# A change to a kernel

A Trainium2 kernel in raw Bass. Each change is traced through the code before it is run; then its result is given, and at the end why.

## The inputs

From the reference program:

~~~python
kernel_name = 'mk_recurrent_d1_jaxref_r4_ec451e'
_drawn_inputs = setup_inputs
def setup_inputs(seed: int=0):
    np.random.seed(seed)
    _w = jnp.asarray
    def _L0_attn_setup():
        import jax, jax.numpy as jnp
        import numpy as np
        B, S, D = (4, 512, 256)
        key = jax.random.key(seed)
        kx, kq, kk, kv = jax.random.split(key, 4)
        bound = float(np.sqrt(6.0 / (D + D)))
        return {'x': jax.random.normal(kx, (B, S, D), dtype=jnp.float32), 'WQ': jax.random.uniform(kq, (D, D), jnp.float32, -bound, bound), 'WK': jax.random.uniform(kk, (D, D), jnp.float32, -bound, bound), 'WV': jax.random.uniform(kv, (D, D), jnp.float32, -bound, bound)}
    _L0_attn_in = _L0_attn_setup()
    def _L0_ffn_setup():
        import jax, jax.numpy as jnp
        import numpy as np
        E = 8
        G = 4
        LG = 2
        TOPK = 2
        ROUTE_SCALE = 1.0
        def _grouped_mm(x, w, counts):
            counts = counts.astype(jnp.int32)
            if hasattr(jax.lax, 'ragged_dot'):
                return jax.lax.ragged_dot(x, w, counts)
            offs = jnp.cumsum(counts)
            eid = jnp.searchsorted(offs, jnp.arange(x.shape[0]), side='right')
            oh = jax.nn.one_hot(eid, w.shape[0], dtype=x.dtype)
            return jnp.einsum('nd,ne,edh->nh', x, oh, w)
        key = jax.random.key(seed)
        ks = jax.random.split(key, 8)
        bs, slen, dim, hid, shid = (2, 512, 256, 128, 256)
        std = 0.02
        return {'x': jax.random.normal(ks[0], (bs, slen, dim), jnp.float32), 'w_gate': jax.random.normal(ks[1], (E, dim), jnp.float32) * std, 'w1': jax.random.normal(ks[2], (E, dim, hid), jnp.float32) * std, 'w2': jax.random.normal(ks[3], (E, hid, dim), jnp.float32) * std, 'w3': jax.random.normal(ks[4], (E, dim, hid), jnp.float32) * std, 'sw1': jax.random.normal(ks[5], (shid, dim), jnp.float32) * std, 'sw2': jax.random.normal(ks[6], (dim, shid), jnp.float32) * std, 'sw3': jax.random.normal(ks[7], (shid, dim), jnp.float32) * std, 'expert_bias': jnp.zeros((E,), jnp.float32)}
    _L0_ffn_in = _L0_ffn_setup()
    _d = {'L0_attn_x': _L0_attn_in['x'], 'L0_attn_WQ': _L0_attn_in['WQ'], 'L0_attn_WK': _L0_attn_in['WK'], 'L0_attn_WV': _L0_attn_in['WV'], 'L0_ffn_w_gate': _L0_ffn_in['w_gate'], 'L0_ffn_w1': _L0_ffn_in['w1'], 'L0_ffn_w2': _L0_ffn_in['w2'], 'L0_ffn_w3': _L0_ffn_in['w3'], 'L0_ffn_sw1': _L0_ffn_in['sw1'], 'L0_ffn_sw2': _L0_ffn_in['sw2'], 'L0_ffn_sw3': _L0_ffn_in['sw3'], 'L0_ffn_expert_bias': _L0_ffn_in['expert_bias']}
    _x0 = _d['L0_attn_x']
    _d['L0_attn_x'] = jax.random.normal(jax.random.fold_in(jax.random.key(seed), 1), (8, 512, 256), dtype=_x0.dtype)
    del _x0
    return _d
def setup_inputs(seed=0):
    import zlib
    import numpy as np
    out = dict(_drawn_inputs(seed))
    spreads = {'L0_ffn_expert_bias': (0.0, 0.8)}
    factors = {'L0_attn_WQ': 8.0,
     'L0_attn_WK': 8.0,
     'L0_attn_WV': 8.0,
     'L0_ffn_w_gate': 8.0,
     'L0_ffn_w1': 8.0,
     'L0_ffn_w2': 8.0,
     'L0_ffn_w3': 8.0,
     'L0_ffn_sw1': 8.0,
     'L0_ffn_sw2': 8.0,
     'L0_ffn_sw3': 8.0}
    for name, (base, spread) in spreads.items():
        noise = np.random.default_rng([zlib.crc32(name.encode()), seed]).standard_normal(out[name].shape)
        drawn = base * np.exp(spread * noise) if base else spread * noise
        out[name] = jnp.asarray(drawn.astype(out[name].dtype))
    for name, factor in factors.items():
        out[name] = (out[name] * factor).astype(out[name].dtype)
    return out
~~~

## The kernel

This version passes the check below. Parts that the changes do not touch are left out, as marked.

~~~python
from contextlib import ExitStack
import concourse.bass as bass
import concourse.mybir as mybir
F32 = mybir.dt.float32
F32R = mybir.dt.float32r
BF16 = mybir.dt.bfloat16
ALU = mybir.AluOpType
ACT = mybir.ActivationFunctionType
AX = mybir.AxisListType
P = 128
EPS = 1e-5
MASKED = -3.0e38
DROPPED = 1.0e38
def build(nc, x, WQ, WK, WV, w_gate, w1, w2, w3, sw1, sw2, sw3, expert_bias, out):
    B, S, D = x.shape
    E, _, H = w1.shape
    T = S // P
    C = D // P
    NT = B * T
    NTOK = B * S
    VG = D + E
    K = 2
    NR = NT * K
    RB = NR // B
    RG = RB // 2
    PAIRS = E * E
    G = 4
    assert S == 512 and D == 256 and H == P and E == 8 and PAIRS == 64 and RG == 4
    with ExitStack() as ctx:
        def sb(name, shape, dt=F32):
            return ctx.enter_context(nc.sbuf_tensor(name, shape, dt))
        def sem(name):
            return ctx.enter_context(nc.semaphore(name))
        bank = [ctx.enter_context(nc.psum_tensor(f"bank{i}", [P, 512], F32)) for i in range(8)]
# ... lines 35 to 43 left out
        before = sb("before", [P, G, G])
# ... lines 45 to 57 left out
        w13 = sb("w13", [P, 2, E, C, H])
# ... lines 59 to 63 left out
        x_ring = sb("x_ring", [P, 2, T, D])
# ... lines 65 to 75 left out
        XT, VV, QT, PT = 2 * C * S, 2 * 2 * T * VG, 2 * C * S, 2 * 2 * S
# ... lines 77 to 80 left out
        SW, HT, SS, OH, PO = 2 * 3 * C * D, 2 * C * S, 2 * RG * 2 * H, RG * P, 2 * RG * PAIRS
        assert SW + HT + SS + 2 * OH + PO + P <= XT + VV + QT + PT
        part_end = [0]
        def part(n):
            part_end[0] += n
            return arena[:, part_end[0] - n:part_end[0]]
# ... lines 87 to 93 left out
        A_T = sb("A_T", [P, P], F32R)
        B_T = sb("B_T", [P, PAIRS])
# ... lines 96 to 99 left out
        gate = w13_flat[:, 2 * C * S:3 * C * S].rearrange("p (t d) -> p t d", t=T)
# ... lines 101 to 107 left out
        A_dram = nc.dram_tensor("A_table", [PAIRS, H], F32).ap()
# ... lines 109 to 113 left out
        RT = NT * E
        ra, rb, rc, rs = [raw_flat[:, n * RT:(n + 1) * RT].rearrange("p (t e) -> p t e", e=E) for n in range(4)]
        scratch_end = [4 * RT]
        def scratch(n):
            scratch_end[0] += n
            return raw_flat[:, scratch_end[0] - n:scratch_end[0]]
# ... lines 120 to 127 left out
        at_least = sb("at_least", [P, NT, K, E], BF16)
        ends = sb("ends", [P, E])
        at_or_past = raw_flat[:, 0:NR * (E - 1)].rearrange("p (r e) -> p r e", e=E - 1)
        g_of = raw_flat[:, 2 * RT:2 * RT + NR]
        sum_w, pair_out = raw_flat[:, 0:H], raw_flat[:, H:H + PAIRS]
        names = """x0_half0 x0_half1 w_loaded x_loaded out_stored0 out_stored1 last_stored experts_loaded
            const_part const_ready wq_turned wq_ready wk_ready m_summed m_hi_ready m_ready wvg_hi wvg_ready gate_turned
            stats_part stats_done rstd_part rstd_done centered xn0_tiles xn_done x_turned x_hi x_lo
            v_summed v_hi v_lo logits_kept q_summed q_hi q_lo scores_done max_done exp_done
            p_turned pT_hi pT_lo pv_done inv_done attn_kept
            sw_turned sw_hi sw_ready xn8_ready tables_summed b_kept a_split a_turned a_ready
            route logits_max shifted route_exp inv_sum scored counted rows_ready
            h1_done h3_done h_silu_done h_mult_done h_hi h_lo o_done gate_done gated summed0 summed1
            bc_done one_hot_done gathered rows_silu rows_hi rows_lo pair_one_hot_done accumulated0 accumulated1
            inv_part wqk_loaded sum_ready sum_turned pairs_ready last_tile_done last_gate_done last_gated last_added a_rows_kept a_stored ids_ready rows_in0 rows_in1 last_summed bias_loaded""".split()
        s = {n: sem(n) for n in names}
        x_v = x.rearrange("b (t p) d -> b p t d", p=P)
        out_v = out.rearrange("b (t p) d -> b p t d", p=P)
        block = ctx.enter_context(nc.Block())
        LOOP1 = B - 2
        LAST_PIECES = (slice(0, 2), slice(2, 3), slice(3, 4))
        WARM_UP = 18
        ROUTE = 20
        ROUTED = 2 + ROUTE * B
        def sequence(i):
            return 0 if i == B - 1 else i + 1
        @block.sync
        def _(sp):
            def load_x(b, slot_b):
                sp.dma_start(x_ring[:, slot_b % 2, :, :], x_v[b, :, :, :]).then_inc(s["x_loaded"], 16)
            for half in range(2):
                t2 = slice(2 * half, 2 * half + 2)
                sp.dma_start(x_ring[:, 0, t2, :], x_v[0, :, t2, :]).then_inc(s[f"x0_half{half}"], 16)
            for n, w in enumerate((WQ, WK)):
                sp.dma_start(raw_qkv[:, n, :, :], w.rearrange("(c p) k -> p c k", p=P)).then_inc(s["wqk_loaded"], 16)
            sp.dma_start(raw_qkv[:, 2, :, :], WV.rearrange("(c p) k -> p c k", p=P)).then_inc(s["w_loaded"], 16)
            sp.dma_start(raw_gate[:, :], w_gate).then_inc(s["w_loaded"], 16)
            sp.dma_start(bias_bc[:, :], expert_bias.unsqueeze(0).to_broadcast([P, E])).then_inc(s["bias_loaded"], 16)
            load_x(1, 1)
            def step(b):
                sp.wait_ge(s["xn_done"], b + 1)
                sp.wait_ge(s["x_loaded"], 16 * b + 16)
                load_x(b + 2, b)
            step(0)
            for n, w in enumerate((sw1, sw3, sw2)):
                sp.dma_start(raw_sw[:, n, :, :], w.rearrange("(c p) k -> p c k", p=P)).then_inc(s["experts_loaded"], 16)
            for n, w in enumerate((w1, w3)):
                sp.dma_start(w13[:, n, :, :, :], w.rearrange("e (c p) h -> p e c h", p=P)).then_inc(s["experts_loaded"], 16)
            sp.dma_start(w2_sb[:, :, :], w2.rearrange("e h d -> h e d")).then_inc(s["experts_loaded"], 16)
            for b in range(1, LOOP1):
                step(b)
            def store(i):
                sp.wait_ge(s[f"summed{i % 2}"], 16 * (i // 2 + 1))
                sp.dma_start(out_v[sequence(i), :, :, :], x_ring[:, i % 2, :, :]).then_inc(s[f"out_stored{i % 2}"], 16)
            sp.wait_ge(s["a_rows_kept"], 1)
            sp.dma_start(A_dram, A_rows[:, :]).then_inc(s["a_stored"], 16)
            for i in range(B - 2):
                store(i)
            sp.wait_ge(s["out_stored1"], 16 * (B // 2 - 1))
            load_x(sequence(B - 1), B - 1)
            store(B - 2)
            for n in (1, 0, 2):
                tiles = LAST_PIECES[n]
                if n == 0:
                    sp.wait_ge(s["last_added"], 1)
                else:
                    sp.wait_ge(s["last_summed"], n)
                sp.dma_start(out_v[0, :, tiles, :], x_ring[:, (B - 1) % 2, tiles, :]).then_inc(s["last_stored"], 16)
            sp.wait_ge(s["out_stored0"], 16 * (B // 2))
            sp.wait_ge(s["last_stored"], 16 * len(LAST_PIECES))
        @block.gpsimd
        def _(pool):
            def made(ins):
                ins.then_inc(s["const_part"], 1)
            made(nc.gpsimd.memset(ident[:, :], 0.0))
            made(nc.gpsimd.memset(causal_bf[:, :], 0.0))
            made(nc.gpsimd.memset(before[:, :, :], 1.0))
            made(nc.gpsimd.memset(neg_half[:, :], -0.5))
            made(nc.gpsimd.memset(eps[:, :], EPS))
            made(nc.gpsimd.memset(zero_bf[:, :], 0.0))
            made(nc.gpsimd.memset(ones_bf[:, :], 1.0))
            pool.wait_ge(s["const_part"], 7)
            made(nc.gpsimd.affine_select(out=ident[:, :], in_=ident[:, :], compare_op=ALU.not_equal, fill=1.0, base=0,
                                         pattern=[[-1, P]], channel_multiplier=1))
            made(nc.gpsimd.affine_select(out=causal_bf[:, :], in_=causal_bf[:, :], compare_op=ALU.is_ge, fill=MASKED,
                                         base=0, pattern=[[-1, P]], channel_multiplier=1))
            made(nc.gpsimd.affine_select(out=before[:, :, :], in_=before[:, :, :], compare_op=ALU.is_ge, fill=0.0, base=-1,
                                         pattern=[[1, G], [-1, G]], channel_multiplier=0))
            pool.wait_ge(s["const_part"], 10)
            nc.gpsimd.tensor_copy(ident_bf[:, :], ident[:, :]).then_inc(s["const_ready"], 1)
            def rstd_of(b):
                pool.wait_ge(s["stats_done"], b + 1)
                nc.gpsimd.tensor_tensor(var_eps[:, :], mv[:, :, 1], eps[:, :], ALU.add).then_inc(s["rstd_part"], 1)
                pool.wait_ge(s["rstd_part"], b + 1)
                if b > 0:
                    pool.wait_ge(s["xn_done"], b)
                nc.gpsimd.tensor_tensor(rstd[:, :], var_eps[:, :], neg_half[:, :], ALU.pow).then_inc(s["rstd_done"], 1)
            def normalise(n, half):
                t2 = slice(2 * half, 2 * half + 2)
                if half == 0:
                    pool.wait_ge(s["x_turned"], C * n)
                nc.gpsimd.tensor_tensor(xn[:, t2, :], x_ring[:, n % 2, t2, :], mv[:, t2, 0:1].to_broadcast([P, 2, D]),
                                        ALU.subtract).then_inc(s["centered"], 1)
                pool.wait_ge(s["centered"], 2 * n - 3 + half)
                ins = nc.gpsimd.tensor_tensor(xn[:, t2, :], xn[:, t2, :], rstd[:, t2].unsqueeze(2).to_broadcast([P, 2, D]),
                                              ALU.mult)
                if half == 1:
                    ins.then_inc(s["xn_done"], 1)
            def iota(dst, pattern, base, mult):
                nc.gpsimd.iota(dst, pattern=pattern, base=base, channel_multiplier=mult,
                               allow_small_or_imprecise_dtypes=True).then_inc(s["const_ready"], 1)
# ... lines 239 to 244 left out
            def keep_logits(b):
                pool.wait_ge(s["v_lo"], T * (b + 1))
                nc.gpsimd.tensor_tensor(logits[:, bass.ds(b * T, T), :], v_ring[:, b % 2, 0, :, D:VG].bitcast(F32),
                                        v_ring[:, b % 2, 1, :, D:VG].bitcast(F32), ALU.add).then_inc(s["logits_kept"], 1)
            def shift_logits(b):
                tiles = bass.ds(b * T, T)
                pool.wait_ge(s["logits_max"], b + 1)
                nc.gpsimd.tensor_tensor(ra[:, tiles, :], logits[:, tiles, :], l_max[:, tiles].unsqueeze(2).to_broadcast([P, T, E]),
                                        ALU.subtract).then_inc(s["shifted"], 1)
            def score(b):
                tiles = bass.ds(b * T, T)
                pool.wait_ge(s["inv_sum"], b + 1)
                nc.gpsimd.tensor_tensor(rc[:, tiles, :], rb[:, tiles, :], l_inv[:, tiles].unsqueeze(2).to_broadcast([P, T, E]),
                                        ALU.mult).then_inc(s["scored"], 1)
                pool.wait_ge(s["scored"], 3 * b + 1)
                nc.gpsimd.tensor_tensor(rs[:, tiles, :], rc[:, tiles, :], bias_bc[:, :].unsqueeze(1).to_broadcast([P, T, E]),
                                        ALU.add).then_inc(s["scored"], 1)
                pool.wait_ge(s["scored"], 3 * b + 2)
                both = rs[:, tiles, :].rearrange("p t (g u) -> p t g u", u=2)
                nc.gpsimd.tensor_tensor(gs[:, tiles, :], both[:, :, :, 0], both[:, :, :, 1], ALU.add).then_inc(s["scored"], 1)
            rstd_of(1)
            keep_logits(0)
            pool.wait_ge(s["bias_loaded"], 16)
            for b in range(0, LOOP1):
                shift_logits(b)
                rstd_of(b + 2)
                normalise(b + 2, 0)
                normalise(b + 2, 1)
                score(b)
                keep_logits(b + 1)
            shift_logits(B - 2)
            score(B - 2)
            keep_logits(B - 1)
            shift_logits(B - 1)
            score(B - 1)
            def add_x(i):
                pool.wait_ge(s["gated"], 2 * (i + 1))
                pool.dma_start(x_ring[:, i % 2, :, :], x_v[sequence(i), :, :, :], accum_op=ALU.add).then_inc(s[f"summed{i % 2}"], 16)
            def fetch_rows(i, g):
                if i > 1:
                    pool.wait_ge(s["rows_silu"], RB * (i - 1) + RG * (g + 1))
                for j in range(RG):
                    r = i * RB + g * RG + j
                    pool.indirect_dma_start(fetched[:, g, j, :], None, A_dram,
                                            bass.IndirectOffsetOnAxis(pair_ids[:, r:r + 1], 0)).then_inc(s[f"rows_in{g}"], 16)
            pool.wait_ge(s["x_turned"], C * B)
            pool.wait_ge(s["a_stored"], 16)
            pool.wait_ge(s["ids_ready"], 1)
            fetch_rows(1, 0)
            fetch_rows(1, 1)
            for i in range(B - 1):
                if i + 2 < B:
                    fetch_rows(i + 2, 0)
                    fetch_rows(i + 2, 1)
                add_x(i)
            pool.wait_ge(s["x_loaded"], 16 * B)
            pool.wait_ge(s["last_gated"], 1)
            slot = x_ring[:, (B - 1) % 2, LAST_PIECES[0], :]
            nc.gpsimd.tensor_tensor(slot, slot, gate[:, LAST_PIECES[0], :], ALU.add).then_inc(s["last_added"], 1)
        @block.tensor
        def _(pe):
            def mm(dst, lhsT, rhs, start, stop, **kw):
                return nc.tensor.matmul(dst, lhsT, rhs, start=start, stop=stop, skip_group_check=True, **kw)
            def split_products(dst, terms, onto=False):
                last = len(terms) - 1
                for n, (lh, ll, rh, rl) in enumerate(terms):
                    mm(dst, lh, rh, n == 0 and not onto, False)
                    mm(dst, lh, rl, False, False)
                    ins = mm(dst, ll, rh, False, n == last)
                return ins
# ... lines 315 to 331 left out
            def turn_x0():
                for t in range(T):
                    if t < T - 1:
                        pe.wait_ge(s["xn0_tiles"], t + 1)
                    else:
                        pe.wait_ge(s["xn_done"], 1)
                    for c in range(C):
                        ins = nc.tensor.transpose(x_bank[c][:, t * P:(t + 1) * P], xn[:, t, c * P:(c + 1) * P], ident[:, :])
                        if t == T - 1:
                            ins.then_inc(s["x_turned"], 1)
            def turn_x(b, c):
                pe.wait_ge(s["xn_done"], b + 1)
                if b > 0:
                    pe.wait_ge(s["q_lo"], C * b)
                for t in range(T):
                    ins = nc.tensor.transpose(x_bank[c][:, t * P:(t + 1) * P], xn[:, t, c * P:(c + 1) * P], ident[:, :])
                ins.then_inc(s["x_turned"], 1)
            def values(b, t):
                tok = slice(t * P, (t + 1) * P)
                dst = v_bank
                if b == 0:
                    dst = first_v_banks[t]
                else:
                    pe.wait_ge(s["v_lo"], T * b + t)
                if t == 0:
                    pe.wait_ge(s["x_lo"], C * (b + 1))
                split_products(dst[:, 0:VG], [(xT_hi_all[:, b, c, tok], xT_lo_all[:, b, c, tok], WVG_hi[:, c, :], WVG_lo[:, c, :])
                                              for c in range(C)]).then_inc(s["v_summed"], 1)
            def queries(b, ec):
                pe.wait_ge(s["x_lo"], C * (b + 1))
                e = slice(ec * P, (ec + 1) * P)
                split_products(x_bank[ec][:, :], [(M_hi[:, c, e], M_lo[:, c, e], xT_hi_all[:, b, c, :], xT_lo_all[:, b, c, :])
                                                  for c in range(C)]).then_inc(s["q_summed"], 1)
            def scores(b, i):
                if i == 0:
                    pe.wait_ge(s["q_lo"], C * (b + 1))
                if i >= 2 or b > 0:
                    pe.wait_ge(s["exp_done"], T * b + i - 1)
                n = (i + 1) * P
                tok = slice(i * P, n)
                dst = sc_bank[i % 2][:, 0:n]
                split_products(dst, [(qT[:, 0, c, tok], qT[:, 1, c, tok], xT_hi_all[:, b, c, 0:n], xT_lo_all[:, b, c, 0:n])
                                     for c in range(C)])
                mm(sc_bank[i % 2][:, i * P:n], ident_bf[:, :], causal_bf[:, :], False, True).then_inc(s["scores_done"], 1)
            def turn_probs(b, i):
                pe.wait_ge(s["exp_done"], T * b + i + 1)
                if i >= 2 or b > 0:
                    pe.wait_ge(s["pT_lo"], T * b + i - 1)
                for j in range(i + 1):
                    ins = nc.tensor.transpose(pt_bank[i % 2][:, j * P:(j + 1) * P], probs[:, i % 2, j * P:(j + 1) * P], ident[:, :])
                ins.then_inc(s["p_turned"], 1)
            def weigh(b, i):
                pe.wait_ge(s["pT_lo"], T * b + i + 1)
                if i > 0 or b > 0:
                    pe.wait_ge(s["attn_kept"], T * b + i)
                split_products(pv_bank[:, 0:D], [(pT[:, i % 2, 0, j * P:(j + 1) * P], pT[:, i % 2, 1, j * P:(j + 1) * P],
                                                  v_ring[:, b % 2, 0, j, 0:D], v_ring[:, b % 2, 1, j, 0:D])
                                                 for j in range(i + 1)]).then_inc(s["pv_done"], 1)
# ... lines 390 to 405 left out
            def step(b):
                p = b + 1
                scores(b, 0)
                turn_x(p, 0)
                scores(b, 1)
                turn_x(p, 1)
                turn_probs(b, 0)
                scores(b, 2)
                scores(b, 3)
                turn_probs(b, 1)
                values(p, 0)
                weigh(b, 0)
                queries(p, 0)
                turn_probs(b, 2)
                values(p, 1)
                queries(p, 1)
                weigh(b, 1)
                values(p, 2)
                turn_probs(b, 3)
                weigh(b, 2)
                values(p, 3)
                weigh(b, 3)
# ... lines 428 to 433 left out
            def turn_sw(n):
                if n == 0:
                    pe.wait_ge(s["experts_loaded"], 16 * 6)
                pe.wait_ge(*((s["q_lo"], C * B) if n < 2 else (s["v_lo"], T * B)))
                for kc in range(C):
                    for dc in range(C):
                        ins = nc.tensor.transpose(sw_bank[n][:, kc * D + dc * P:kc * D + (dc + 1) * P],
                                                  raw_sw[:, n, dc, kc * P:(kc + 1) * P], ident[:, :])
                ins.then_inc(s["sw_turned"], 1)
            table_bank = [x_bank[0], x_bank[1]]
            def table(n, quarter):
                pe.wait_ge(s["xn8_ready"], 1)
                pe.wait_ge(s["sw_ready"], 1 + n)
                for g in range(quarter * E // 4, (quarter + 1) * E // 4):
                    for c in range(C):
                        ins = mm(table_bank[n][:, g * 8:(g + 1) * 8], w13[:, n, g, c, :], xn8[:, c, :],
                                 c == 0, c == C - 1)
                ins.then_inc(s["tables_summed"], 1)
# ... lines 452 to 471 left out
            def hidden(i, hc, w, dst, done):
                b = sequence(i)
                if i > 0:
                    pe.wait_ge(s["h_mult_done"], C * i + hc - (C - 1))
                hid = slice(hc * P, (hc + 1) * P)
                split_products(dst[hc][:, :], [(swT[:, 0, w, c, hid], swT[:, 1, w, c, hid], xT_hi_all[:, b, c, :], xT_lo_all[:, b, c, :])
                                               for c in range(C)]).then_inc(s[done], 1)
            def routed_out():
                mm(o_bank[:, 0:D], zero_bf[:, 0:P], zero_bf[:, :], True, False)
                pe.wait_ge(s["pairs_ready"], 1)
                for g in range(E):
                    mm(o_bank[0:8, 0:D], pair_out[:, g * 8:(g + 1) * 8], w2_sb[:, g, :], False, False)
            def out_tile(t, dst, onto=False):
                tok = slice(t * P, (t + 1) * P)
                return split_products(dst, [(hT[:, 0, c, tok], hT[:, 1, c, tok], swT[:, 0, 2, c, :], swT[:, 1, 2, c, :])
                                            for c in range(C)], onto=onto)
            def shared_out(i, half):
                if half == 0:
                    pe.wait_ge(s["h_lo"], C * (i + 1))
                if half == 1 or 0 < i < B - 1:
                    pe.wait_ge(s["gate_done"], 2 * i + half)
                for u in range(2):
                    ins = out_tile(2 * half + u, o_bank[:, u * D:(u + 1) * D], onto=i == B - 1 and u == 0)
                ins.then_inc(s["o_done"], 1)
            def spread_pairs(i, g):
                if g == 1:
                    pe.wait_ge(s["one_hot_done"], 1)
                for j in range(RG):
                    r = g * RG + j
                    ins = mm(bc_bank[:, j * P:(j + 1) * P], pair_rows[:, bass.ds(i * RB + r, 1)].to_broadcast([P, P]), ident_bf[:, :], True, True)
                ins.then_inc(s["bc_done"], 1)
            def gather(i, g):
                pe.wait_ge(s["one_hot_done"], 2 * i + g + 1)
                if g == 1:
                    pe.wait_ge(s["rows_silu"], RG)
                for j in range(RG):
                    ins = mm(g_bank[:, j * H:(j + 1) * H], one_hot_T[:, g, j * P:(j + 1) * P], A_stack, True, True)
                ins.then_inc(s["gathered"], 1)
            def accumulate(i, g):
                pe.wait_ge(s["rows_lo"], 2 * i + g + 1)
                pe.wait_ge(s["pair_one_hot_done"], 2 * i + g + 1)
                for j in range(RG):
                    ins = mm(acc_bank[0:PAIRS, 0:2 * H], pair_one_hot[:, g, j, :],
                             silu_split[:, g, j, :, :].rearrange("p h d -> p (h d)"), False, True)
                ins.then_inc(s[f"accumulated{g}"], 1)
# ... lines 517 to 544 left out
            def step2(i):
                hidden(i, 0, 0, h1_bank, "h1_done")
                hidden(i, 0, 1, h3_bank, "h3_done")
                shared_out(i - 1, 0)
                accumulate(i - 1, 0)
                hidden(i, 1, 0, h1_bank, "h1_done")
                shared_out(i - 1, 1)
                hidden(i, 1, 1, h3_bank, "h3_done")
                accumulate(i - 1, 1)
# ... lines 554 to 567 left out
            nc.tensor.transpose(bc_bank[:, 0:PAIRS], sum_w[0:PAIRS, :], ident[0:PAIRS, 0:PAIRS]).then_inc(s["sum_turned"], 1)
            pe.wait_ge(s["gate_done"], 2 * i)
            routed_out()
            shared_out(i, 0)
            pe.wait_ge(s["rows_silu"], RB * B)
            for t, dst in ((2, g_bank), (3, bc_bank)):
                out_tile(t, dst[:, 0:D]).then_inc(s["last_tile_done"], 1)
        @block.scalar
        def _(act):
            sc_bank, pt_bank, pv_bank, v_bank, x_bank = bank[0:2], bank[2:4], bank[4], bank[5], bank[6:8]
            first_v_banks = [bank[5], bank[4], bank[2], bank[3]]
            def copy(dst, src, scale=1.0):
                return nc.scalar.activation(dst, src, ACT.Copy, scale=scale)
            def x_high(b, c):
                act.wait_ge(s["x_turned"], C * b + c + 1)
                copy(xT_hi_all[:, b, c, :], x_bank[c][:, :]).then_inc(s["x_hi"], 1)
            def v_high(b, t):
                src = first_v_banks[t] if b == 0 else v_bank
                act.wait_ge(s["v_summed"], T * b + t + 1)
                copy(v_ring[:, b % 2, 0, t, :], src[:, 0:VG]).then_inc(s["v_hi"], 1)
            def q_high(b, c):
                act.wait_ge(s["q_summed"], C * b + c + 1)
                if c == 0 and (b > 0):
                    act.wait_ge(s["scores_done"], T * b)
                copy(qT[:, 0, c, :], x_bank[c][:, :]).then_inc(s["q_hi"], 1)
            def soft(b, i):
                act.wait_ge(s["max_done"], T * b + i + 1)
                if i >= 2 or b > 0:
                    act.wait_ge(s["p_turned"], T * b + i - 1)
                if b > 0:
                    act.wait_ge(s["inv_done"], T * b + i + 1 - T)
                n = (i + 1) * P
                nc.scalar.activation(probs[:, i % 2, 0:n], sc_bank[i % 2][:, 0:n], ACT.Exp, bias=neg_max[:, i:i + 1],
                                     accum_out=row_sum[:, i:i + 1]).then_inc(s["exp_done"], 1)
            def p_high(b, i):
                act.wait_ge(s["p_turned"], T * b + i + 1)
                if i >= 2 or b > 0:
                    act.wait_ge(s["pv_done"], T * b + i - 1)
                n = (i + 1) * P
                copy(pT[:, i % 2, 0, 0:n], pt_bank[i % 2][:, 0:n]).then_inc(s["pT_hi"], 1)
            def keep_attn(b, i):
                act.wait_ge(s["pv_done"], T * b + i + 1)
                act.wait_ge(s["inv_done"], T * b + i + 1)
                copy(attn_all[:, b * T + i, :], pv_bank[:, 0:D], scale=row_inv[:, i:i + 1]).then_inc(s["attn_kept"], 1)
            def exp_logits(b):
                tiles = bass.ds(b * T, T)
                act.wait_ge(s["shifted"], b + 1)
                nc.scalar.activation(rb[:, tiles, :], ra[:, tiles, :], ACT.Exp).then_inc(s["route_exp"], 1)
# ... lines 616 to 633 left out
            def step(b):
                p = b + 1
                soft(b, 0)
                x_high(p, 0)
                soft(b, 1)
                p_high(b, 0)
                x_high(p, 1)
                exp_logits(b)
                v_high(p, 0)
                p_high(b, 1)
                soft(b, 2)
                keep_attn(b, 0)
                q_high(p, 0)
                v_high(p, 1)
                p_high(b, 2)
                soft(b, 3)
                q_high(p, 1)
                keep_attn(b, 1)
                v_high(p, 2)
                p_high(b, 3)
                keep_attn(b, 2)
                v_high(p, 3)
                keep_attn(b, 3)
# ... lines 657 to 662 left out
            def sw_high(n):
                act.wait_ge(s["sw_turned"], n + 1)
                copy(swT[:, 0, n, :, :].rearrange("p c d -> p (c d)"), sw_bank[n][:, :]).then_inc(s["sw_hi"], 1)
# ... lines 666 to 688 left out
            def silu_hidden(i, hc):
                act.wait_ge(s["h1_done"], C * i + hc + 1)
                if i > 0:
                    act.wait_ge(s["h_mult_done"], C * i + hc - (C - 1))
                nc.scalar.activation(h_silu[:, hc, :], h1_bank[hc][:, :], ACT.Silu).then_inc(s["h_silu_done"], 1)
            def h_high(i, hc):
                act.wait_ge(s["h_mult_done"], C * i + hc + 1)
                if i > 0:
                    act.wait_ge(s["o_done"], 2 * i)
                copy(hT[:, 0, hc, :], h_full[:, hc, :]).then_inc(s["h_hi"], 1)
            def silu_rows(i, g):
                act.wait_ge(s["route"], ROUTED)
# ... lines 701 to 709 left out
                    nc.scalar.activation(row_silu[:, g, j, :], rows, ACT.Silu,
                                         scale=w_rows[:, bass.ds(i * RB + r, 1)]).then_inc(s["rows_silu"], 1)
            def rows_high(i, g):
                act.wait_ge(s["rows_silu"], RB * i + RG * (g + 1))
                if i > 0:
                    act.wait_ge(s[f"accumulated{g}"], i)
                for j in range(RG):
                    weight = w_rows[:, :].rearrange("p (t k) -> p t k", k=K)[:, bass.ds(i * T + (g * RG + j) // K, 1), j % K]
                    ins = copy(silu_split[:, g, j, 0, :], row_silu[:, g, j, :], scale=weight)
                ins.then_inc(s["rows_hi"], 1)
            def silu_out(i, half):
                act.wait_ge(s["o_done"], 2 * i + half + 1)
                if isinstance(i, int) and i < 2:
                    act.wait_ge(s["xn_done"], B - 1 + i)
                elif i < B - 1:
                    act.wait_ge(s[f"out_stored{i % 2}"], 16 * (i // 2))
                to = gate if i == B - 1 else x_ring[:, i % 2, :, :]
                nc.scalar.activation(to[:, 2 * half:2 * half + 2, :].rearrange("p t d -> p (t d)"), o_bank[:, :],
                                     ACT.Silu).then_inc(s["gate_done"], 1)
            silu_hidden(0, 0)
            h_high(0, 0)
            silu_rows(0, 0)
            silu_hidden(0, 1)
            rows_high(0, 0)
            silu_rows(0, 1)
            h_high(0, 1)
            rows_high(0, 1)
            def step2(i):
                silu_hidden(i, 0)
                silu_out(i - 1, 0)
                silu_rows(i, 0)
                rows_high(i, 0)
                silu_hidden(i, 1)
                silu_rows(i, 1)
                silu_out(i - 1, 1)
                h_high(i, 0)
                h_high(i, 1)
                rows_high(i, 1)
# ... lines 748 to 750 left out
            silu_hidden(i, 0)
            silu_rows(i, 0)
            rows_high(i, 0)
            silu_rows(i, 1)
            silu_out(i - 1, 0)
            rows_high(i, 1)
            silu_hidden(i, 1)
            silu_out(i - 1, 1)
            h_high(i, 0)
            h_high(i, 1)
            silu_out(i, 0)
            for t, src in ((2, g_bank), (3, bc_bank)):
                act.wait_ge(s["last_tile_done"], t - 1)
                nc.scalar.activation(gate[:, t, :], src[:, 0:D], ACT.Silu).then_inc(s["last_gate_done"], 1)
        @block.vector
        def _(dve):
            sc_bank, pt_bank, pv_bank, v_bank, x_bank = bank[0:2], bank[2:4], bank[4], bank[5], bank[6:8]
            first_v_banks = [bank[5], bank[4], bank[2], bank[3]]
            def low(dst, src, high):
                return nc.vector.tensor_tensor(dst, src, high.bitcast(F32), ALU.subtract)
            def stats(b, t):
                if b == 0:
                    dve.wait_ge(s[f"x0_half{t // 2}"], 16)
                elif t == 0:
                    dve.wait_ge(s["x_loaded"], 16 * (b + 1) - 16)
                if t == T - 1 and (b > 2):
                    dve.wait_ge(s["centered"], 2 * b - 4)
                ins = nc.vector.bn_stats(bn[:, t, :], x_ring[:, b % 2, t, :])
                if t == T - 1:
                    ins.then_inc(s["stats_part"], 1)
            def mean_var(b):
                dve.wait_ge(s["const_ready"], 1)
                dve.wait_ge(s["stats_part"], b + 1)
                if b > 0:
                    dve.wait_ge(s["rstd_part"], b)
                for t in range(T):
                    ins = nc.vector.bn_aggr(mv[:, t, :], bn[:, t, :])
                ins.then_inc(s["stats_done"], 1)
            def scale_x(b, t):
                if t == 0:
                    dve.wait_ge(s["rstd_done"], b + 1)
                    if b > 0:
                        dve.wait_ge(s["x_turned"], C * b)
                ins = nc.vector.tensor_scalar(xn[:, t, :], x_ring[:, b, t, :], mv[:, t, 0:1], rstd[:, t:t + 1],
                                              ALU.subtract, ALU.mult)
                if t == T - 1:
                    ins.then_inc(s["xn_done"], 1)
                elif b == 0:
                    ins.then_inc(s["xn0_tiles"], 1)
            def x_low(b, c):
                dve.wait_ge(s["x_hi"], C * b + c + 1)
                low(xT_lo_all[:, b, c, :], x_bank[c][:, :], xT_hi_all[:, b, c, :]).then_inc(s["x_lo"], 1)
            def v_low(b, t):
                src = first_v_banks[t] if b == 0 else v_bank
                dve.wait_ge(s["v_hi"], T * b + t + 1)
                low(v_ring[:, b % 2, 1, t, :], src[:, 0:VG], v_ring[:, b % 2, 0, t, :]).then_inc(s["v_lo"], 1)
            def q_low(b, c):
                dve.wait_ge(s["q_hi"], C * b + c + 1)
                low(qT[:, 1, c, :], x_bank[c][:, :], qT[:, 0, c, :]).then_inc(s["q_lo"], 1)
            def row_max(b, i):
                dve.wait_ge(s["scores_done"], T * b + i + 1)
                nc.vector.tensor_reduce(neg_max[:, i:i + 1], sc_bank[i % 2][:, 0:(i + 1) * P], AX.X, ALU.max,
                                        negate=True).then_inc(s["max_done"], 1)
            def p_low(b, i):
                dve.wait_ge(s["pT_hi"], T * b + i + 1)
                n = (i + 1) * P
                low(pT[:, i % 2, 1, 0:n], pt_bank[i % 2][:, 0:n], pT[:, i % 2, 0, 0:n]).then_inc(s["pT_lo"], 1)
            def invert(b, i):
                dve.wait_ge(s["exp_done"], T * b + i + 1)
                if b > 0:
                    dve.wait_ge(s["attn_kept"], T * b + i + 1 - T)
                nc.vector.reciprocal(row_inv[:, i:i + 1], row_sum[:, i:i + 1]).then_inc(s["inv_done"], 1)
            def logits_max(b):
                dve.wait_ge(s["logits_kept"], b + 1)
                tiles = bass.ds(b * T, T)
                nc.vector.tensor_reduce(l_max[:, tiles], logits[:, tiles, :], AX.X, ALU.max).then_inc(s["logits_max"], 1)
            def logits_sum(b):
                dve.wait_ge(s["route_exp"], b + 1)
                tiles = bass.ds(b * T, T)
                nc.vector.tensor_reduce(l_sum[:, tiles], rb[:, tiles, :], AX.X, ALU.add).then_inc(s["inv_part"], 1)
            def logits_inv(b):
                dve.wait_ge(s["inv_part"], b + 1)
                tiles = bass.ds(b * T, T)
                nc.vector.reciprocal(l_inv[:, tiles], l_sum[:, tiles]).then_inc(s["inv_sum"], 1)
# ... lines 835 to 889 left out
            dve.wait_ge(s["route"], 1)
            nc.vector.tensor_tensor(pair_of_partition[:, :], partition[:, :], upper[:, :], ALU.add).then_inc(s["route"], 1)
            x_low(0, 0)
            x_low(0, 1)
# ... lines 894 to 912 left out
            def step(b, norm=True):
                p = b + 1
                n = b + 2
                routes = b > 0
                def also(*steps):
                    if routes:
                        for k in steps:
                            route(b - 1, k)
                if norm:
                    stats(n, 0)
                also(0)
                row_max(b, 0)
                also(1)
                logits_max(b)
                also(2)
                if norm:
                    stats(n, 1)
                row_max(b, 1)
                also(3)
                if norm:
                    stats(n, 2)
                x_low(p, 0)
                also(4, 5)
                x_low(p, 1)
                p_low(b, 0)
                also(6)
                row_max(b, 2)
                also(7)
                if norm:
                    stats(n, 3)
                logits_sum(b)
                also(8)
                if norm:
                    mean_var(n)
                also(9)
                v_low(p, 0)
                also(10)
                invert(b, 0)
                invert(b, 1)
                also(11)
                p_low(b, 1)
                also(12)
                row_max(b, 3)
                also(13)
                v_low(p, 1)
                also(14)
                p_low(b, 2)
                also(15, 16)
                q_low(p, 0)
                logits_inv(b)
                invert(b, 2)
                v_low(p, 2)
                p_low(b, 3)
                also(17)
                invert(b, 3)
                also(18)
                q_low(p, 1)
                v_low(p, 3)
                also(19)
# ... lines 972 to 977 left out
            def sw_low(n):
                dve.wait_ge(s["sw_hi"], n + 1)
                low(swT[:, 1, n, :, :].rearrange("p c d -> p (c d)"), sw_bank[n][:, :],
                    swT[:, 0, n, :, :].rearrange("p c d -> p (c d)")).then_inc(s["sw_ready"], 1)
            def also(*steps):
                for k in steps:
                    route(b - 1, k)
# ... lines 985 to 989 left out
            nc.vector.tensor_tensor(xn8[:, :, :], xT_hi_all[:, 0, :, 0:8].bitcast(F32), xT_lo_all[:, 0, :, 0:8].bitcast(F32),
                                    ALU.add).then_inc(s["xn8_ready"], 1)
            also(2)
            invert(b, 0)
# ... lines 994 to 1032 left out
            dve.wait_ge(s["route"], ROUTED + 2)
            nc.vector.tensor_reduce(g_of, at_or_past, AX.X, ALU.add).then_inc(s["route"], 1)
            dve.wait_ge(s["route"], ROUTED + 3)
            nc.vector.scalar_tensor_tensor(out=pair_rows[:, :], in0=g_of, scalar=float(E),
                                           in1=e_of[:, :, :].rearrange("p t k -> p (t k)"),
                                           op0=ALU.mult, op1=ALU.add).then_inc(s["rows_ready"], 1)
            h1_bank, h3_bank, o_bank, bc_bank, g_bank, acc_bank = bank[0:2], bank[2:4], bank[4], bank[5], bank[6], bank[7]
            def pair_one_hots(i, g):
                if i > 0:
                    dve.wait_ge(s[f"accumulated{g}"], i)
                elif g == 0:
                    dve.wait_ge(s["rows_ready"], 1)
                nc.vector.tensor_tensor(pair_one_hot[:, g, :, :], iota_pair[:, :].unsqueeze(1).to_broadcast([P, RG, PAIRS]),
                                        pair_rows[:, bass.ds(i * RB + g * RG, RG)].unsqueeze(2).to_broadcast([P, RG, PAIRS]),
                                        ALU.is_equal).then_inc(s["pair_one_hot_done"], 1)
            def one_hot(i, g):
                dve.wait_ge(s["bc_done"], g + 1)
                nc.vector.tensor_scalar(one_hot_T[:, g, :], bc_bank[:, :], pair_of_partition[:, 0:1], None,
                                        ALU.is_equal).then_inc(s["one_hot_done"], 1)
            def h_mult(i, hc):
                dve.wait_ge(s["h_silu_done"], C * i + hc + 1)
                dve.wait_ge(s["h3_done"], C * i + hc + 1)
                if i > 0:
                    dve.wait_ge(s["h_lo"], C * i + hc + 1 - C)
                nc.vector.tensor_tensor(h_full[:, hc, :], h3_bank[hc][:, :], h_silu[:, hc, :], ALU.mult).then_inc(s["h_mult_done"], 1)
            def h_low(i, hc):
                dve.wait_ge(s["h_hi"], C * i + hc + 1)
                low(hT[:, 1, hc, :], h_full[:, hc, :], hT[:, 0, hc, :]).then_inc(s["h_lo"], 1)
            def rows_low(i, g):
                dve.wait_ge(s["rows_hi"], 2 * i + g + 1)
                for j in range(RG):
                    ins = nc.vector.scalar_tensor_tensor(out=silu_split[:, g, j, 1, :], in0=row_silu[:, g, j, :],
                                                         scalar=w_rows[:, bass.ds(i * RB + g * RG + j, 1)],
                                                         in1=silu_split[:, g, j, 0, :].bitcast(F32),
                                                         op0=ALU.mult, op1=ALU.subtract)
                ins.then_inc(s["rows_lo"], 1)
            def gate_attn(i, half):
                dve.wait_ge(s["gate_done"], 2 * i + half + 1)
                b = sequence(i)
                g2 = x_ring[:, i % 2, 2 * half:2 * half + 2, :]
                return nc.vector.tensor_tensor(g2, g2, attn_all[:, bass.ds(b * T + 2 * half, 2), :], ALU.mult)
            pair_one_hots(0, 0)
            h_mult(0, 0)
            nc.vector.tensor_scalar(pair_ids[:, :], pair_rows[:, :], 8.0, None, ALU.add).then_inc(s["ids_ready"], 1)
            one_hot(0, 0)
            one_hot(0, 1)
            h_low(0, 0)
            dve.wait_ge(s["tables_summed"], 8)
            nc.vector.tensor_copy(B_T[:, :], bank[7][:, 0:PAIRS]).then_inc(s["b_kept"], 1)
            h_mult(0, 1)
            rows_low(0, 0)
            h_low(0, 1)
            pair_one_hots(0, 1)
            def step2(i):
                rows_low(i - 1, 1)
                gate_attn(i - 1, 0).then_inc(s["gated"], 1)
                h_mult(i, 0)
                pair_one_hots(i, 0)
                rows_low(i, 0)
                h_mult(i, 1)
                gate_attn(i - 1, 1).then_inc(s["gated"], 1)
                h_low(i, 0)
                pair_one_hots(i, 1)
                h_low(i, 1)
            for i in range(1, B - 1):
                step2(i)
            i = B - 1
            pair_one_hots(i, 0)
            rows_low(i - 1, 1)
            h_mult(i, 0)
            pair_one_hots(i, 1)
            rows_low(i, 0)
            gate_attn(i - 1, 0).then_inc(s["gated"], 1)
            rows_low(i, 1)
            h_mult(i, 1)
            dve.wait_ge(s["accumulated0"], B)
            dve.wait_ge(s["accumulated1"], B)
            nc.vector.tensor_reduce(sum_w[0:PAIRS, :], acc_bank[0:PAIRS, 0:2 * H].rearrange("p (h d) -> p d h", h=2),
                                    AX.X, ALU.add).then_inc(s["sum_ready"], 1)
            dve.wait_ge(s["sum_turned"], 1)
            nc.vector.tensor_tensor(pair_out, bc_bank[:, 0:PAIRS], B_T[:, :], ALU.mult).then_inc(s["pairs_ready"], 1)
            gate_attn(i - 1, 1).then_inc(s["gated"], 1)
            h_low(i, 0)
            h_low(i, 1)
            dve.wait_ge(s["x_loaded"], 16 * B)
            def times_attn(n):
                tiles = LAST_PIECES[n]
                if n == 0:
                    dve.wait_ge(s["gate_done"], 2 * i + 1)
                else:
                    dve.wait_ge(s["last_gate_done"], n)
                nc.vector.tensor_tensor(gate[:, tiles, :], gate[:, tiles, :], attn_all[:, tiles, :], ALU.mult).then_inc(s["last_gated"], 1)
            def plus_x(n):
                tiles = LAST_PIECES[n]
                slot = x_ring[:, i % 2, tiles, :]
                dve.wait_ge(s["last_gated"], n + 1)
                nc.vector.tensor_tensor(slot, slot, gate[:, tiles, :], ALU.add).then_inc(s["last_summed"], 1)
            times_attn(0)
            times_attn(1)
# ... lines 1132 to 1134 left out
NAMES = ["L0_attn_x", "L0_attn_WQ", "L0_attn_WK", "L0_attn_WV", "L0_ffn_w_gate", "L0_ffn_w1", "L0_ffn_w2", "L0_ffn_w3",
         "L0_ffn_sw1", "L0_ffn_sw2", "L0_ffn_sw3", "L0_ffn_expert_bias"]
def kernel(**inputs):
# ... lines 1138 to 1142 left out
    for name in NAMES:
        a = np.ascontiguousarray(inputs[name])
        arrays[f"in_{name}"] = a
        args.append(nc.dram_tensor(f"in_{name}", a.shape, mybir.dt.from_np(a.dtype), kind="ExternalInput").ap())
    out = nc.dram_tensor("out", inputs["L0_attn_x"].shape, F32, kind="ExternalOutput").ap()
# ... lines 1148 to 1151 left out
~~~

## The check

Each version is built for the chip and then run in the instruction-level simulator with its race detector on. The run must end, and the outputs must be finite and agree with the reference within bounds. A version can fail by a data race, a semaphore race, a deadlock, NaN or inf, wrong values, a read of memory that it has not written, or a refusal by the build. The simulator fills memory that was never written with NaN and refuses most reads of bytes that still belong to an earlier tile.

## Change 1, to the kernel above

~~~diff
--- before.py
+++ after.py
@@ -137,7 +137,7 @@
             p_turned pT_hi pT_lo pv_done inv_done attn_kept
             sw_turned sw_hi sw_ready xn8_ready tables_summed b_kept a_split a_turned a_ready
             route logits_max shifted route_exp inv_sum scored counted rows_ready
-            h1_done h3_done h_silu_done h_mult_done h_hi h_lo o_done gate_done gated summed0 summed1
+            h1_done h3_done h_silu_done h_mult_done h_hi h_lo o_done gate_done gated summed
             bc_done one_hot_done gathered rows_silu rows_hi rows_lo pair_one_hot_done accumulated0 accumulated1
             inv_part wqk_loaded sum_ready sum_turned pairs_ready last_tile_done last_gate_done last_gated last_added a_rows_kept a_stored ids_ready rows_in0 rows_in1 last_summed bias_loaded""".split()
         s = {n: sem(n) for n in names}
@@ -176,16 +176,22 @@
             sp.dma_start(w2_sb[:, :, :], w2.rearrange("e h d -> h e d")).then_inc(s["experts_loaded"], 16)
             for b in range(1, LOOP1):
                 step(b)
+            def reload_x(i):
+                sp.wait_ge(s["x_loaded"], 16 * (B + i - 1))
+                load_x(sequence(i), i)
             def store(i):
-                sp.wait_ge(s[f"summed{i % 2}"], 16 * (i // 2 + 1))
+                sp.wait_ge(s["summed"], 2 * (i + 1))
                 sp.dma_start(out_v[sequence(i), :, :, :], x_ring[:, i % 2, :, :]).then_inc(s[f"out_stored{i % 2}"], 16)
+                sp.wait_ge(s[f"out_stored{i % 2}"], 16 * (i // 2 + 1))
+            sp.wait_ge(s["xn_done"], B)
+            reload_x(0)
+            reload_x(1)
             sp.wait_ge(s["a_rows_kept"], 1)
             sp.dma_start(A_dram, A_rows[:, :]).then_inc(s["a_stored"], 16)
-            for i in range(B - 2):
+            for i in range(B - 1):
                 store(i)
-            sp.wait_ge(s["out_stored1"], 16 * (B // 2 - 1))
-            load_x(sequence(B - 1), B - 1)
-            store(B - 2)
+                if i + 2 < B:
+                    reload_x(i + 2)
             for n in (1, 0, 2):
                 tiles = LAST_PIECES[n]
                 if n == 0:
@@ -193,7 +199,6 @@
                 else:
                     sp.wait_ge(s["last_summed"], n)
                 sp.dma_start(out_v[0, :, tiles, :], x_ring[:, (B - 1) % 2, tiles, :]).then_inc(s["last_stored"], 16)
-            sp.wait_ge(s["out_stored0"], 16 * (B // 2))
             sp.wait_ge(s["last_stored"], 16 * len(LAST_PIECES))
         @block.gpsimd
         def _(pool):
@@ -277,9 +282,6 @@
             keep_logits(B - 1)
             shift_logits(B - 1)
             score(B - 1)
-            def add_x(i):
-                pool.wait_ge(s["gated"], 2 * (i + 1))
-                pool.dma_start(x_ring[:, i % 2, :, :], x_v[sequence(i), :, :, :], accum_op=ALU.add).then_inc(s[f"summed{i % 2}"], 16)
             def fetch_rows(i, g):
                 if i > 1:
                     pool.wait_ge(s["rows_silu"], RB * (i - 1) + RG * (g + 1))
@@ -292,12 +294,10 @@
             pool.wait_ge(s["ids_ready"], 1)
             fetch_rows(1, 0)
             fetch_rows(1, 1)
-            for i in range(B - 1):
-                if i + 2 < B:
-                    fetch_rows(i + 2, 0)
-                    fetch_rows(i + 2, 1)
-                add_x(i)
-            pool.wait_ge(s["x_loaded"], 16 * B)
+            for i in range(2, B):
+                fetch_rows(i, 0)
+                fetch_rows(i, 1)
+            pool.wait_ge(s["x_loaded"], 16 * (2 * B - 1))
             pool.wait_ge(s["last_gated"], 1)
             slot = x_ring[:, (B - 1) % 2, LAST_PIECES[0], :]
             nc.gpsimd.tensor_tensor(slot, slot, gate[:, LAST_PIECES[0], :], ALU.add).then_inc(s["last_added"], 1)
@@ -719,12 +719,9 @@
                 ins.then_inc(s["rows_hi"], 1)
             def silu_out(i, half):
                 act.wait_ge(s["o_done"], 2 * i + half + 1)
-                if isinstance(i, int) and i < 2:
-                    act.wait_ge(s["xn_done"], B - 1 + i)
-                elif i < B - 1:
-                    act.wait_ge(s[f"out_stored{i % 2}"], 16 * (i // 2))
-                to = gate if i == B - 1 else x_ring[:, i % 2, :, :]
-                nc.scalar.activation(to[:, 2 * half:2 * half + 2, :].rearrange("p t d -> p (t d)"), o_bank[:, :],
+                if i > 0:
+                    act.wait_ge(s["summed"], 2 * (i - 1) + half + 1)
+                nc.scalar.activation(gate[:, 2 * half:2 * half + 2, :].rearrange("p t d -> p (t d)"), o_bank[:, :],
                                      ACT.Silu).then_inc(s["gate_done"], 1)
             silu_hidden(0, 0)
             h_high(0, 0)
@@ -1069,8 +1066,13 @@
             def gate_attn(i, half):
                 dve.wait_ge(s["gate_done"], 2 * i + half + 1)
                 b = sequence(i)
-                g2 = x_ring[:, i % 2, 2 * half:2 * half + 2, :]
+                g2 = gate[:, 2 * half:2 * half + 2, :]
                 return nc.vector.tensor_tensor(g2, g2, attn_all[:, bass.ds(b * T + 2 * half, 2), :], ALU.mult)
+            def add_x(i, half):
+                dve.wait_ge(s["x_loaded"], 16 * (B + i))
+                dve.wait_ge(s["gated"], 2 * i + half + 1)
+                slot = x_ring[:, i % 2, 2 * half:2 * half + 2, :]
+                nc.vector.tensor_tensor(slot, slot, gate[:, 2 * half:2 * half + 2, :], ALU.add).then_inc(s["summed"], 1)
             pair_one_hots(0, 0)
             h_mult(0, 0)
             nc.vector.tensor_scalar(pair_ids[:, :], pair_rows[:, :], 8.0, None, ALU.add).then_inc(s["ids_ready"], 1)
@@ -1087,6 +1089,7 @@
                 rows_low(i - 1, 1)
                 gate_attn(i - 1, 0).then_inc(s["gated"], 1)
                 h_mult(i, 0)
+                add_x(i - 1, 0)
                 pair_one_hots(i, 0)
                 rows_low(i, 0)
                 h_mult(i, 1)
@@ -1094,6 +1097,7 @@
                 h_low(i, 0)
                 pair_one_hots(i, 1)
                 h_low(i, 1)
+                add_x(i - 1, 1)
             for i in range(1, B - 1):
                 step2(i)
             i = B - 1
@@ -1104,6 +1108,7 @@
             rows_low(i, 0)
             gate_attn(i - 1, 0).then_inc(s["gated"], 1)
             rows_low(i, 1)
+            add_x(i - 1, 0)
             h_mult(i, 1)
             dve.wait_ge(s["accumulated0"], B)
             dve.wait_ge(s["accumulated1"], B)
@@ -1114,7 +1119,8 @@
             gate_attn(i - 1, 1).then_inc(s["gated"], 1)
             h_low(i, 0)
             h_low(i, 1)
-            dve.wait_ge(s["x_loaded"], 16 * B)
+            add_x(i - 1, 1)
+            dve.wait_ge(s["x_loaded"], 16 * (2 * B - 1))
             def times_attn(n):
                 tiles = LAST_PIECES[n]
                 if n == 0:
~~~

### Trace

1. Hunks in order, with B = 8, T = 4, C = 2.
 - `names`: `summed0 summed1` become one `summed`.
 - SP: new `reload_x(i)` on `x_loaded`. `store(i)` waits `summed` and then its own `out_stored`. `xn_done >= B` and reloads 0 and 1 precede the A store. The tail load of sequence B-1 becomes `reload_x(7)`, and the final `out_stored0` wait goes.
 - Pool: the accumulating DMA `add_x` goes with its `gated` wait. `fetch_rows` runs for i = 2..7, and the `x_loaded` wait becomes 16*(2*B-1).
 - ACT: `silu_out` always writes `gate`. Its `xn_done`/`out_stored` waits are replaced by a `summed` wait when i > 0.
 - DVE: `gate_attn` works in `gate`; new `add_x(i, half)` adds `gate` into `x_ring`; four call sites; the last `x_loaded` constant changes.

2. Names. Is any old name still used? The printed waits on `summed0`/`summed1` were in `store` and Pool's `add_x`, and both are rewritten or removed. An unprinted use would fail at the lookup, but none is visible.

3. `x_loaded` counts. `load_x(1, 1)` gives 16, and six `step(b)` loads (x2..x7) reach 112.
 - `reload_x(0)` waits 16*7 = 112 and leads to 128; `reload_x(1)` waits 128 and leads to 144.
 - After `store(0)`, `reload_x(2)` waits 144 and leads to 160. After `store(5)`, `reload_x(7)` waits 224 and leads to 240 = 16*15.
 - `add_x(i)` waits 16*(8+i): 128 for i = 0, 176 for i = 3, 224 for i = 6. The tail waits 240.
 Can two in-flight loads fill one count? The Trainium skill's DMA page warns of exactly that for a shared semaphore. Each reload waits for the full count of the one before it, so only one is in flight and every value is exact.

4. `x_ring` reuse. Do reloads 0 and 1 overwrite x6 and x7 while they are being read? `sp.wait_ge(s["xn_done"], B)` needs all eight normalisations. The last is Pool's half-1 multiply of n = 7, which comes after its `centered` wait, so both subtracts have finished. `stats(7)` precedes `stats_done`, hence `rstd`, hence that multiply. Later reloads follow `sp.wait_ge(s[f"out_stored{i % 2}"], 16 * (i // 2 + 1))`: 16 for i = 0, 16 for i = 1, 48 for i = 5. The store has therefore read the slot before the load of i+2 overwrites it. `store(6)` waits for 64, the fourth even store, which replaces the removed final wait.

5. `summed` counts. DVE issues (0,0), (0,1), (1,0) and so on, and `add_x(i, h)` brings the count to 2i+h+1. `store(i)` waits 2(i+1), so both halves are in. Only DVE increments it, by 1 each time, so no other increment can meet a wait.

6. Is there a cycle? DVE's `add_x(i-1, 0)` in `step2(i)` needs reload i-1, which needs `store(i-3)` and so `summed` 2(i-2); those adds are from earlier trips. ACT's `silu_out(i-1, 1)` in its `step2(i)` waits `summed` 2(i-2)+2, made at the end of DVE's `step2(i-1)`. DVE's last trip places `add_x(6, 0)` after `gate_attn(6, 0)` and needs `x_loaded` 224, from reload 6 after `store(4)`, which needs `summed` 10. On Pool, `fetch_rows(i, g)` keeps its `rows_silu` wait, which is what protects `fetched`. No wait points forward.

7. `gate` against w13. `gate` is `w13_flat[:, 2048:3072]`, that is w3 of experts 0 to 3, read by `table(1, ...)`. It used to be written only at i = 7; now `silu_out(0, 0)` writes it. Could that precede the table matmuls? That write waits `o_done >= 1`, from `shared_out(0, 0)`, which waits `h_lo >= 2`. `h_low(0, 1)` is issued on DVE after `dve.wait_ge(s["tables_summed"], 8)`, so the table reads are finished. Other aliases of w13_flat are in lines left out, so nothing is claimed of them.

8. New operands. The DVE add has two SBUF F32 inputs starting at partition 0 and an F32 output, so quadrants agree. ACT reads PSUM and writes SBUF. Both are legal.

9. `gate` between trips. `silu_out(i, h)` overwrites half h, last read by `add_x(i-1, h)`. `act.wait_ge(s["summed"], 2 * (i - 1) + half + 1)` is exactly that add's count: i = 1, h = 0 gives 1; i = 3, h = 1 gives 6; i = 6, h = 1 gives 12; i = 7, h = 0 gives 13. Through `silu_out`, the reuse is covered.

10. `gate` in the last sequence. `silu_out(7, 1)` is never called. Tiles 2 and 3 are written by ACT's own loop:
 `act.wait_ge(s["last_tile_done"], t - 1)` then `nc.scalar.activation(gate[:, t, :], src[:, 0:D], ACT.Silu)`.
 That loop has no `summed` wait. What holds it behind `add_x(6, 1)`, which reads `gate[:, 2:4, :]`?
 - The last ACT wait on `summed` is 13, in `silu_out(7, 0)`; `add_x(6, 1)` makes 14.
 - `last_tile_done` comes from PE's `out_tile(2)`. Before it on PE stand `pairs_ready`, `shared_out(7, 0)` with `h_lo >= 16`, and `rows_silu` 64.
 - DVE's tail order is `pairs_ready`, `gate_attn(6, 1)`, `h_low(7, 0)`, `h_low(7, 1)`, then the new `add_x(i - 1, 1)`. `h_lo` reaches 16 at `h_low(7, 1)`, before the add is issued.
 So the chain to ACT's write covers `gate_attn(6, 1)` but stops one instruction short of `add_x(6, 1)`.

11. Could unprinted PE lines 554 to 567 close it? They stand before PE's `sum_turned` transpose. DVE waits `sum_turned` before `pairs_ready`, which precedes `add_x(6, 1)` on DVE's queue. A PE wait there for anything that the add causes would hang. The ACT lines from `silu_out(i, 0)` to the end are printed, and so are PE's after `sum_turned`. No ordering exists.

12. Is it a hazard in substance? If the add is late (it still waits `x_loaded` 224 and `gated` 14), ACT replaces sequence 6's gated product in tiles 2 and 3 with sequence 0's silu, so wrong sums would be stored. In ordinary timing the add probably runs while PE does the twelve matmuls of `shared_out` and those of `out_tile(2)`, so values may come out right, but the read and the overwrite remain unordered. In the earlier form `gate` had no reader from sequence 6, so this pair is new.

13. Rest of the tail. `times_attn(1)` waits `last_gate_done` 1, `plus_x` waits `last_gated`, and Pool's last piece waits `x_loaded` 240 and `last_gated`. These are ordered.

14. Weighing. Reload counts, slot reuse, the w13 overlay and the steady trips all hold. The one fault is a write-after-read on `gate[:, 2:4, :]`: ACT's last-tile Silu against DVE's `add_x(6, 1)`. The missing edge is independent of schedule, so the race detector should report it even when the values are right. The forecast is a data race.

Verdict before the run: it fails with a data race (chance of passing: 6 in 100).

### Result

The version failed with a data race.

~~~text
RaceCondition: Single-core race (core 0)
WRITE(w13) without proper synchronization with prior op READ(w13) which is DVE instruction #576, but this WRITE is only synchronized with DVE instructions through #575.
Prior Instruction I-4314 : DVE TensorTensor wait:S[gated]>=14 out=[dt.float32@x_ring_set+512:[[2048, 128], [1, 512]]] in=[dt.float32@x_ring_set+512:[[2048, 128], [1, 512]], dt.float32@w13_set+2560:[[4096, 128], [1, 512]]] op=AluOpType.add  update:S[summed]++1
Current Instruction I-3158 : ACT Activation wait:S[last_tile_done]>=1 out=[dt.float32@w13_set+2560:[[4096, 128], [1, 256]]] in=[dt.float32@bank6_set:[[512, 128], [1, 256]], 0, 1, 0] func=ActivationFunctionType.Silu  update:S[last_gate_done]++1
~~~

## Trying a fix

Step 10 found this fault: DVE #576, I-4314, is `add_x(6, 1)`, still reading `gate` tiles 2 and 3; I-3158 is ACT's tile 2 Silu, ordered only through #575. The loop needs `summed` at 14; one wait before it covers both tiles.

~~~diff
--- before.py
+++ after.py
@@ -757,4 +757,5 @@
             h_high(i, 1)
             silu_out(i, 0)
+            act.wait_ge(s["summed"], 2 * (B - 1))
             for t, src in ((2, g_bank), (3, bc_bank)):
                 act.wait_ge(s["last_tile_done"], t - 1)
~~~

`summed` reaches 14 only when `add_x(6, 1)`, the last of fourteen adds, has finished, so both tail writes follow its read. The add needs reload 6, which follows `store(4)`, and `gated` 14; its DVE predecessors need only ACT work issued before the new wait, so no cycle is visible. DVE alone increments the count. The remaining risk is a later fault, or one in left-out lines, that this race hid. Chance of passing: 88 in 100.

The patched version passed the check.

The pass confirms that the one wait cures the race, with the rest of change 1 kept. It gives up only the overlap of ACT's Silus of tiles 2 and 3 with `add_x(6, 1)`; tile 3, which the message does not name, overlaps that read too, so no unneeded order is added. The printed lines show no other place to mend. The patched version was not run on a chip.

## Why change 1 failed

The deciding rule is the Trainium skill's overview page: engines run in parallel and synchronise only through semaphores, and unsynced access to the same memory is a real hazard. Before the change, `gate_attn(6, 1)` worked in `x_ring` and `gate` had no reader on trip 6, so ACT's closing loop needed no such wait. On a chip the overwrite could corrupt sequence 7's sum; whether it does is not run.

The trace in hindsight. The forecast was right, by the real cause. Step 10 decided it: it found ACT's last `summed` wait one count short of the add, and the message bears out its "stops one instruction short". The counts recompute: `x_loaded` 112, 128, 144, 224, 240; `out_stored` 16, 48, 64; `summed` 1, 6, 12, 13. Three details are false, and none touches the forecast. Step 1 calls the tail load that of sequence B-1, but `load_x(sequence(B - 1), B - 1)` loads sequence 0. Step 2 lists Pool's `add_x` among the waits on `summed0`/`summed1`, but it waited on `gated` and only raised them. Step 12 speaks of sequence 6, but trip 6 works on sequence 7, since `sequence(i)` is i + 1 below the last trip. Step 11 excluded the left-out PE lines by argument rather than by sight, and the message settles that doubt: nothing there ordered the pair. Step 7 left the other aliases of w13_flat open; the patched version's pass shows no fault there in the simulator. Step 12's guess about ordinary timing is not run.

To carry over. When a change makes a buffer shared by all loop trips that only the last trip used, check that every writer of it, including a hand-written tail that bypasses the helper carrying the new wait, is ordered after the last reader has finished, by that reader's semaphore count or by another chain of waits.
